# A change to a kernel

A Trainium2 kernel in raw Bass. Each change is traced through the code before it is run; then its result is given, and at the end why.

## The inputs

From the reference program:

~~~python
kernel_name = 'mk_conv_preact_d2_conv_nchw8_71512b'
_drawn_inputs = setup_inputs
def setup_inputs(seed: int = 0):
    np.random.seed(seed)
    _w = jnp.asarray
    def _rec_inputs():
        import jax
        import jax.numpy as jnp
        _gk = jax.random.key(seed)
        x = -9.629e-05 + 1 * jax.random.normal(jax.random.fold_in(_gk, 1), (8, 8, 1024, 1024), jnp.float32)
        return x
    x = _rec_inputs()
    def _L0_conv_setup():
        import jax, jax.numpy as jnp
        import numpy as np
        import math
        B, C_IN, C_OUT = (32, 8, 8)
        H, W = (1024, 1024)
        KH, KW = (3, 3)
        STRIDE = 1
        PAD = 1
        key = jax.random.key(seed)
        k1, k2, k3 = jax.random.split(key, 3)
        stdv = math.sqrt(1.0 / (C_IN * KH * KW))
        x = jax.random.normal(k1, (B, C_IN, H, W), dtype=jnp.float32)
        weight = jax.random.uniform(k2, (C_OUT, C_IN, KH, KW), dtype=jnp.float32, minval=-stdv, maxval=stdv)
        bias = jax.random.uniform(k3, (C_OUT,), dtype=jnp.float32, minval=-stdv, maxval=stdv)
        return {'input': x, 'weight': weight, 'bias': bias}
    _L0_conv_all = _L0_conv_setup()
    _L0_conv_in = {k: v for k, v in _L0_conv_all.items() if k in ('weight', 'bias', )}
    del _L0_conv_all
    def _L1_conv_setup():
        import jax, jax.numpy as jnp
        import numpy as np
        key = jax.random.key(seed)
        k1, k2, k3 = jax.random.split(key, 3)
        x = jax.random.normal(k1, (16, 8, 1024, 1024), dtype=jnp.float32)
        weight = jax.random.normal(k2, (8, 8, 3, 3), dtype=jnp.float32) * 0.1
        bias = jax.random.normal(k3, (8,), dtype=jnp.float32) * 0.1
        return {'x': x, 'weight': weight, 'bias': bias}
    _L1_conv_all = _L1_conv_setup()
    _L1_conv_in = {k: v for k, v in _L1_conv_all.items() if k in ('weight', 'bias', )}
    del _L1_conv_all
    return {
        "x": x,
        "L0_conv_weight": _L0_conv_in["weight"],
        "L0_conv_bias": _L0_conv_in["bias"],
        "L1_conv_weight": _L1_conv_in["weight"],
        "L1_conv_bias": _L1_conv_in["bias"],
    }
def setup_inputs(seed=0):
    import zlib
    import numpy as np
    out = dict(_drawn_inputs(seed))
    spreads = {}
    factors = {}
    for name, (base, spread) in spreads.items():
        noise = np.random.default_rng([zlib.crc32(name.encode()), seed]).standard_normal(out[name].shape)
        drawn = base * np.exp(spread * noise) if base else spread * noise
        out[name] = jnp.asarray(drawn.astype(out[name].dtype))
    for name, factor in factors.items():
        out[name] = (out[name] * factor).astype(out[name].dtype)
    return out
~~~

## The kernel

This version passes the check below. Lines that stand in the diff are not repeated here, as marked.

~~~python
from contextlib import ExitStack
import concourse.bass as bass
from concourse import mybir
F32 = mybir.dt.float32
ALU = mybir.AluOpType
ACT = mybir.ActivationFunctionType
AX_X = mybir.AxisListType.X
P = 128
CH = 8
IMAGES = 8
SIDE = 1024
GROUPS = 4
GROUP_CH = CH // GROUPS
GROUP_SIZE = GROUP_CH * SIDE * SIDE
EPS = 1e-5
BANK = 512
KW = 3
ROWS = P // CH
HALF = P // 2
TILE = P // 4
BLOCKS = SIDE // ROWS
UNITS = BLOCKS // 2
TRIP = 4
TRIPS = UNITS // TRIP
SLOTS = 2 * TRIP
LAST_SLOT = SLOTS - 1
PASSES = 2 * IMAGES
MAIN, ABOVE = range(2)
QUARTERS = P // TILE
HALVES = SIDE // BANK
RING = 4
EVICTS = 3
FREE = 6
STAT_ROWS = 256
# ... lines 35 to 42 stand in the diff
MEETS = (((0, 0, 2, 0), (1, 1, 3, 0), (2, 2, 3, 0), (3, 3, 3, 0)), ((2, 0, 0, 2), (3, 0, 1, 1)))
BANDS = 2 * QUARTERS * sum(len(m) for m in MEETS)
def stat_at(g):
    return [i for i in range(STATS) if STAT_UNITS[i] == g]
# ... lines 47 to 53 stand in the diff
        def sb(name, shape, dt=F32):
            return ctx.enter_context(nc.sbuf_tensor(name, shape, dt))
        def sem(name):
            return ctx.enter_context(nc.semaphore(name))
        x_tile = sb("x_tile", [P, SLOTS, SIDE + 2])
        out_tile = sb("out_tile", [P, RING, 2, SIDE])
        stat_tile = sb("stat_tile", [P, STAT_SLOTS, STAT_PARTS * BANK])
        head = sb("head", [P, SIDE])
        pad_row = sb("pad_row", [P, SIDE])
        zeros = sb("zeros", [P, SIDE])
# ... lines 64 to 102 stand in the diff
        stat_loaded = [sem(f"stat_loaded{s}") for s in range(STAT_SLOTS)]
        stat_used = sem("stat_used")
        unit_begun, results_seen = sem("unit_begun"), sem("results_seen")
        sums_begun = sem("sums_begun")
        rows_wanted, rows_asked = sem("rows_wanted"), sem("rows_asked")
        half_added, conv_done = sem("half_added"), sem("conv_done")
        evicted, mid_taken = sem("evicted"), sem("mid_taken")
# ... lines 110 to 116 stand in the diff
        def units_through(n, g):
            return 2 * UNITS * n + (g + 1)
        def blocks_through(n, g):
            return 16 * (2 * TRIPS * n + (g // TRIP + 1))
        def stores_before(n, g):
            return 32 * (2 * UNITS // RING * n + g // RING)
        def evicts_through(n, g, parts):
            return EVICTS * 2 * UNITS * n + (EVICTS * g + parts + FREE)
        block = ctx.enter_context(nc.Block())
        @block.sync
        def _(sp):
            def load_stat(n, i, used):
                s = i % STAT_SLOTS
                if used is not None:
# ... lines 131 to 138 stand in the diff
                               2 * UNITS * n + 1)
                    sp.sem_inc(rows_wanted)
                    load_stat(n + 1, i, STATS * n + (STATS + i + 1 - STAT_SLOTS))
            for i in range(STAT_SLOTS):
                load_stat(0, i, None)
            for i in range(STAT_SLOTS, STATS):
                load_stat(0, i, i + 1 - STAT_SLOTS)
            with sp.Fori(0, IMAGES - 1) as n:
                image(n)
            for s in range(RING):
# ... lines 149 to 158 stand in the diff
                made[0] += 1
                instruction.then_inc(constants, 1)
                pool.wait_ge(constants, made[0])
            pool.wait_ge(constants, 1)
# ... lines 163 to 180 stand in the diff
                if layer == 0:
                    to = mid[bass.ds(n, 1), CH * row:CH * (row + ROWS), :].rearrange("n a w -> (n a) w")
                else:
                    to = out_by_row[row:row + ROWS, bass.ds(n, 1)].rearrange("r n c w -> r (n c) w")
                pool.wait_ge(evicted, evicts_through(n, g, EVICTS if i else 1))
                pool.sem_inc(results_seen)
                pool.dma_start(to, out_tile[:, g % RING, i]).then_inc(stored[g % RING], 16)
# ... lines 188 to 194 stand in the diff
                    for i in range(2):
                        store(n, g, i)
        @block.scalar
# ... lines 198 to 203 stand in the diff
                r, lo, hi, tap = met
                act.dma_start(band[start + CH * r:start + CH * (r + 1), layer, kind, :,
                                   CH * lo:CH * (hi + 1)],
                              taps[layer, :, :, CH * tap:CH * (tap + hi - lo + 1)]) \
                   .then_inc(setup_loaded, 16)
            for layer in range(2):
                for q in range(QUARTERS):
                    for kind in (MAIN, ABOVE):
                        for met in MEETS[kind]:
                            load_taps(layer, kind, TILE * q, met)
            def rows_of(layer, n, first, rows):
                if layer == 0:
                    return x_by_row[first:first + rows, bass.ds(n, 1)].rearrange("r n c w -> r (n c) w")
                return mid[bass.ds(n, 1), CH * first:CH * (first + rows), :] \
                    .rearrange("n a w -> (n a) w")
            def load_block(layer, n, b):
                first = ROWS * b + 1
                rows = ROWS - 1 if b == BLOCKS - 1 else ROWS
                act.dma_start(x_tile[0:CH * rows, b % SLOTS, 1:SIDE + 1],
                             rows_of(layer, n, first, rows)).then_inc(rows_loaded[b % SLOTS], 16)
            def load_head(layer, n):
                act.dma_start(head[P - CH:P, :], rows_of(layer, n, 0, 1)).then_inc(head_loaded, 16)
            def load_last_pad(layer, n):
                act.wait_ge(pad_row_filled, 2 * n + (layer + 1))
                act.sem_inc(rows_asked)
                act.dma_start(x_tile[P - CH:P, LAST_SLOT, 1:SIDE + 1], pad_row[0:CH, :]) \
                    .then_inc(last_pad_loaded, 16)
            def load_next(n, g, last_image):
                layer, u = divmod(g, UNITS)
                if g == UNITS:
                    for s in range(RING):
                        act.wait_ge(stored[s], stores_before(n, UNITS + s))
                        act.sem_inc(rows_asked)
                if g == UNITS - TRIP:
                    for s in range(RING):
                        act.wait_ge(stored[s], stores_before(n, UNITS - TRIP - RING + s))
                        act.sem_inc(rows_asked)
                if layer == 1 and u == 0 and not last_image:
                    load_head(0, n + 1)
                if layer == 0 and u == RING:
                    act.wait_ge(stored[0], stores_before(n, RING))
                    act.sem_inc(rows_asked)
                    load_head(1, n)
                def load(to, of):
                    at = g + to
                    if at // UNITS < 2:
                        load_block(at // UNITS, n, 2 * (at % UNITS) + of)
                    elif not last_image:
                        load_block(0, n + 1, 2 * (at % UNITS) + of)
                if (g + TRIP - 1) % UNITS == UNITS - 1:
                    load_last_pad(layer, n)
                    load(TRIP, 0)
                    act.wait_ge(last_pad_loaded, 32 * n + 16 * (layer + 1))
                    act.sem_inc(rows_asked)
                    load(TRIP - 1, 1)
                else:
                    load(TRIP - 1, 1)
                    load(TRIP, 0)
            def evict(n, g, first_image, last_image):
                layer, u = divmod(g, UNITS)
                slot, parity = g % RING, g % 2
                act.wait_ge(conv_done, units_through(n, g))
                if g >= RING or not first_image:
                    act.wait_ge(stored[slot], stores_before(n, g))
                if layer == 0 and u >= RING:
                    act.wait_ge(mid_taken, UNITS * n + (u - RING + 1))
                if layer == 1 and u < RING:
                    act.wait_ge(mid_taken, UNITS * n + (UNITS + u - RING + 1))
                act.activation(out_tile[:, slot, 0], conv[:, parity, 0], ACT.Identity,
                               bias=bias[:, 0:1]).then_inc(evicted, 1)
                act.activation(out_tile[HALF:P, slot, 1], conv[0:HALF, parity, 1], ACT.Identity,
                               bias=bias[0:HALF, 0:1]).then_inc(evicted, 1)
# ... lines 276 to 286 stand in the diff
            for b in range(LAST_SLOT):
                load_block(0, 0, b)
            image(0, first_image=True)
            with act.Fori(1, IMAGES - 1) as n:
                image(n)
            image(IMAGES - 1, last_image=True)
        @block.tensor
        def _(pe):
            def sums(p):
# ... lines 296 to 317 stand in the diff
            def columns_of(parity, i, quarter, c):
                column = TILE * ((quarter + 2 * i) % 4)
                return conv[column:column + TILE, parity, i, c * BANK:(c + 1) * BANK]
            def add(parity, j, c, kw):
                first, end = c == 0 and kw == 0, c == 1 and kw == KW - 1
                for i in range(2):
                    slot = 2 * j + i
                    for q in range(QUARTERS):
                        part = slice(TILE * q, TILE * (q + 1))
                        nc.tensor.matmul(columns_of(parity, i, q, c), wts[part, MAIN, kw],
                                         rows_of(TILE * q, TILE, slot, c, kw), start=first, stop=end)
                    for q in range(QUARTERS):
                        above = (q - 1) % QUARTERS
                        part = slice(TILE * above, TILE * (above + 1))
                        last = nc.tensor.matmul(columns_of(parity, i, q, 1 - c), wts[part, ABOVE, kw],
                                                rows_of(TILE * above, TILE,
                                                        slot if q else (slot - 1) % SLOTS, 1 - c, kw),
                                                start=first, stop=end)
                return last
            def convolve(p, t, j):
                parity = j % 2
                for i in range(2):
                    pe.wait_ge(rows_loaded[2 * j + i], 16 * (TRIPS * p + t) + 16)
                pe.wait_ge(evicted, EVICTS * (UNITS * p + TRIP * t) + (EVICTS * (j - 1) + FREE))
                pe.sem_inc(unit_begun)
                for kw in range(KW):
                    last = add(parity, j, 0, kw)
                last.then_inc(half_added, 1)
                pe.wait_ge(half_added, UNITS * p + TRIP * t + (j + 1))
                pe.sem_inc(unit_begun)
                for kw in range(KW):
                    last = add(parity, j, 1, kw)
                last.then_inc(conv_done, 1)
            pe.wait_ge(setup_loaded, SETUP)
            pe.wait_ge(constants, CONSTANTS)
            with pe.Fori(0, PASSES) as p:
                sums(p)
                pe.wait_ge(pads_written, p + 1)
                pe.wait_ge(wts_ready, p + 1)
                pe.sem_inc(unit_begun)
                with pe.Fori(0, TRIPS) as t:
                    for j in range(TRIP):
# ... lines 360 to 366 stand in the diff
                return instruction.then_inc(chain, 1)
            def wait_for_all():
                dve.wait_ge(chain, begun[0] + steps[0])
            def take_x(n, i, turn):
                s = i % STAT_SLOTS
                dve.wait_ge(stat_loaded[s], 16 * (n * (STATS // STAT_SLOTS) + turn))
                for q in range(STAT_PARTS):
                    last = dve.bn_stats(bn_x[:, i * STAT_PARTS + q, :],
                                        stat_tile[:, s, q * BANK:(q + 1) * BANK])
                last.then_inc(stat_used, 1)
            def take_mid(n, u):
                for i in range(2):
                    dve.wait_ge(evicted, evicts_through(n, u, EVICTS if i else 1))
                    for h in range(HALVES):
# ... lines 381 to 487 stand in the diff
            wait_for_all()
# ... lines 489 to 495 stand in the diff
                        last = dve.bn_stats(
                            bn_x[:, bass.ds(k * (STAT_SLOTS * STAT_PARTS) + (s * STAT_PARTS + q), 1), :]
                            .rearrange("p a b -> p (a b)"),
# ... lines 499 to 504 stand in the diff
            image(IMAGES - 1, True)
def _taps(weight, np):
    return np.transpose(np.asarray(weight)[:, :, ::-1, :], (1, 3, 2, 0)).reshape(CH, KW, -1)
def _group_sums(np):
    channel, row = np.arange(P) % CH, np.arange(P) // CH
    same = (channel[:, None] // GROUP_CH) == (channel[None, :] // GROUP_CH)
    inner = (row >= 1) & (row <= ROWS - 2)
    parts = (same / (ROWS * GROUP_CH), same * inner[:, None] / GROUP_SIZE,
             same * (row == 0)[:, None] / GROUP_SIZE,
             same * (row == ROWS - 1)[:, None] / GROUP_SIZE)
    return np.ascontiguousarray(np.stack(parts, axis=1), dtype=np.float32)
def kernel(x, L0_conv_weight, L0_conv_bias, L1_conv_weight, L1_conv_bias):
    import numpy as np
    import concourse.bacc as bacc
    from concourse.bass_utils import run_bass_kernel_spmd
    biases = np.stack([np.asarray(L0_conv_bias), np.asarray(L1_conv_bias)], axis=1)
    arrays = {
        "x_dram": np.ascontiguousarray(x),
        "taps_dram": np.ascontiguousarray(np.stack([_taps(L0_conv_weight, np),
                                                    _taps(L1_conv_weight, np)])),
        "bias_dram": np.ascontiguousarray(np.tile(biases, (ROWS, 1))),
        "group_sums_dram": _group_sums(np),
    }
    nc = bacc.Bacc("TRN2", target_bir_lowering=False, num_devices=1)
    args = [nc.dram_tensor(name, a.shape, mybir.dt.from_np(a.dtype), kind="ExternalInput").ap()
            for name, a in arrays.items()]
    out = nc.dram_tensor("out_dram", (IMAGES, CH, SIDE, SIDE), F32, kind="ExternalOutput").ap()
    conv_preact_blocks(nc, *args, out)
    result = run_bass_kernel_spmd(nc, [arrays], core_ids=[0])
    return result.results[0]["out_dram"]
~~~

## The check

Each version is built for the chip and then run in the instruction-level simulator with its race detector on. The run must end, and the outputs must be finite and agree with the reference within bounds. A version can fail by a data race, a semaphore race, a deadlock, NaN or inf, wrong values, a read of memory that it has not written, or a refusal by the build. The simulator fills memory that was never written with NaN and refuses most reads of bytes that still belong to an earlier tile.

## Change 1, to the kernel above

~~~diff
--- before.py
+++ after.py
@@ -35,8 +35,13 @@
 STATS = CH * SIDE // STAT_ROWS
 STAT_SLOTS = 4
 STAT_PARTS = STAT_ROWS * SIDE // P // BANK
-PER_GROUP = STATS * STAT_PARTS // GROUPS
-MID_PARTS = UNITS * 2 * HALVES
+STAT_PAIRS = STAT_ROWS // CH // 2
+PARTS = UNITS * 2 * HALVES
+LATE = 2
+LATE_PARTS = LATE * 2 * HALVES
+SPLIT_AT = (0, PARTS - LATE_PARTS, PARTS)
+SHARES = (1 - LATE / UNITS, LATE / UNITS)
+assert STATS * STAT_PARTS == PARTS and STAT_PARTS == 2 * HALVES
 STAT_UNITS = sorted(list(range(0, 60, 2)) + [31, 33])
 STAT_AHEAD = 2
 assert len(STAT_UNITS) == STATS
@@ -47,7 +52,7 @@
 def conv_preact_blocks(nc: bass.Bass, x: bass.AP, taps: bass.AP, bias_in: bass.AP,
                        group_sums: bass.AP, out: bass.AP):
     mid = nc.dram_tensor("mid_dram", (IMAGES, SIDE * CH, SIDE), F32).ap()
-    x_rows = x.rearrange("n c h w -> (n c h) w")
+    x_by_pair = x.rearrange("n c (h a) w -> h n c (a w)", a=2)
     x_by_row = x.rearrange("n c h w -> h n c w")
     out_by_row = out.rearrange("n c h w -> h n c w")
     with ExitStack() as ctx:
@@ -64,39 +69,38 @@
         one = sb("one", [P, TILE])
         ones = sb("ones", [P, SLOTS, 2])
         band = sb("band", [P, 2, 2, KW, TILE])
-        ident = sb("ident", [P, 2, TILE])
+        ident = sb("ident", [P, 2, KW, TILE])
         is_first = sb("is_first", [P, 1])
         is_above = sb("is_above", [P, 1])
+        of_layer = sb("of_layer", [P, 2])
         same_group = sb("same_group", [P, P])
+        sum_parts = sb("sum_parts", [P, 2, P])
+        taps_in = sb("taps_in", [P, KW * KW * CH])
+        tap_sum = sb("tap_sum", [P, CH])
+        sum_taps = sb("sum_taps", [P, P])
         bias_col = sb("bias_col", [P, 2])
-        own_group = sb("own_group", [P, GROUPS])
-        mid_group = sb("mid_group", [P, GROUPS])
-        average = sb("average", [P, P])
         wts = sb("wts", [P, 2, KW, TILE])
-        plain = sb("plain", [P, 2, KW, TILE])
         bias = sb("bias", [P, 1])
-        bn_x = sb("bn_x", [P, STATS * STAT_PARTS, 6])
-        bn_mid = sb("bn_mid", [P, MID_PARTS, 6])
-        mv_x = sb("mv_x", [P, GROUPS, 2])
-        mv_mid = sb("mv_mid", [P, 2])
-        share = sb("share", [P, GROUPS])
-        mean = sb("mean", [P, GROUPS])
-        shift = sb("shift", [P, GROUPS])
-        var = sb("var", [P, GROUPS])
-        root = sb("root", [P, GROUPS])
-        rstd = sb("rstd", [P, GROUPS])
-        newton = sb("newton", [P, GROUPS])
-        picked = sb("picked", [P, 2, GROUPS])
+        bn_x = sb("bn_x", [P, PARTS, 6])
+        bn_mid = sb("bn_mid", [P, PARTS, 6])
+        mv = sb("mv", [P, 2, 2])
+        shift = sb("shift", [P, 2])
+        share = sb("share", [P, 2])
+        var = sb("var", [P, 1])
+        root = sb("root", [P, 1])
+        rstd = sb("rstd", [P, 1])
+        newton = sb("newton", [P, 1])
         own_mean = sb("own_mean", [P, 1])
         own_rstd = sb("own_rstd", [P, 1])
         taken = sb("taken", [P, 1])
         above = sb("above", [P, 1])
         conv = ctx.enter_context(nc.psum_tensor("conv", [P, 2, 2, SIDE], F32))
         setup_loaded = sem("setup_loaded")
-        SETUP = 16 * (BANDS + 2)
+        SETUP = 16 * (BANDS + 4)
         bands_zeroed = sem("bands_zeroed")
         constants = sem("constants")
-        CONSTANTS = 1 + 2 * QUARTERS + 2 + 2
+        CONSTANTS = 1 + 2 * QUARTERS + 2 + 2 + 2 + 2 * ROWS
+        tap_sums = sem("tap_sums")
         rows_loaded = [sem(f"rows_loaded{s}") for s in range(SLOTS)]
         head_loaded, last_pad_loaded = sem("head_loaded"), sem("last_pad_loaded")
         stored = [sem(f"stored{s}") for s in range(RING)]
@@ -110,7 +114,7 @@
         mean_share, mean_summed = sem("mean_share"), sem("mean_summed")
         var_share, var_summed, var_read = sem("var_share"), sem("var_summed"), sem("var_read")
         root_done = sem("root_done")
-        mean_known, pad_row_filled = sem("mean_known"), sem("pad_row_filled")
+        mean_known, above_known, pad_row_filled = sem("mean_known"), sem("above_known"), sem("pad_row_filled")
         taken_known, bias_summed = sem("taken_known"), sem("bias_summed")
         pads_written, wts_ready = sem("pads_written"), sem("wts_ready")
         chain = sem("chain")
@@ -131,8 +135,8 @@
                     sp.wait_ge(stat_used, used)
                     sp.sem_inc(rows_wanted)
                 sp.dma_start(stat_tile[:, s],
-                             x_rows[bass.ds((n * STATS + i) * STAT_ROWS, STAT_ROWS), :]
-                             .rearrange("(p a) w -> p (a w)", p=P)).then_inc(stat_loaded[s], 16)
+                             x_by_pair[STAT_PAIRS * i:STAT_PAIRS * (i + 1), bass.ds(n, 1)]
+                             .rearrange("h n c w -> h (n c) w")).then_inc(stat_loaded[s], 16)
             def image(n):
                 for i in range(STATS):
                     sp.wait_ge(conv_done, units_through(n, STAT_UNITS[i] - 1) if STAT_UNITS[i] else
@@ -149,10 +153,11 @@
                 sp.wait_ge(stored[s], stores_before(IMAGES - 1, 2 * UNITS + s))
         @block.gpsimd
         def _(pool):
-            pool.memset(ident[:, :, :], 0.0)
+            pool.memset(ident[:, :, :, :], 0.0)
+            pool.memset(of_layer[:, :], 0.0)
+            pool.memset(sum_taps[:, :], 0.0)
             pool.memset(is_first[:, :], 0.0)
             pool.memset(is_above[:, :], 0.0)
-            pool.memset(average[:, :], 1.0 / P)
             pool.memset(one[:, :], 1.0).then_inc(constants, 1)
             made = [1]
             def alone(instruction):
@@ -163,18 +168,27 @@
             for q in range(QUARTERS):
                 part = slice(TILE * q, TILE * (q + 1))
                 for kind, moved in ((MAIN, CH), (ABOVE, -3 * CH)):
-                    alone(pool.affine_select(ident[part, kind], one[part, :], [[-1, TILE]],
+                    alone(pool.affine_select(ident[part, kind, 1], one[part, :], [[-1, TILE]],
                                              ALU.is_equal, 0.0, moved, 1))
             part = slice(P - TILE, P)
             alone(pool.affine_select(is_first[part, :], one[part, 0:1], [[0, 1]],
                                      ALU.is_ge, 0.0, -3 * CH, 1))
             alone(pool.affine_select(is_above[part, :], one[part, 0:1], [[0, 1]],
                                      ALU.is_ge, 0.0, 3 * CH - 1, -1))
+            for layer in range(2):
+                part = slice(TILE * layer, TILE * (layer + 1))
+                alone(pool.affine_select(of_layer[part, layer:layer + 1], one[part, 0:1], [[0, 1]],
+                                         ALU.is_ge, 0.0, CH - 1, -1))
             pool.wait_ge(setup_loaded, SETUP)
-            alone(pool.tensor_scalar(own_group[:, :], same_group[:, 0:CH:GROUP_CH],
-                                     float(ROWS * GROUP_CH), 0.0, ALU.mult, ALU.add))
-            alone(pool.tensor_scalar(mid_group[:, :], same_group[:, 0:CH:GROUP_CH],
-                                     float(ROWS * GROUP_CH * GROUPS), 0.0, ALU.mult, ALU.add))
+            for late in range(2):
+                alone(pool.tensor_scalar(sum_parts[:, late], same_group[:, :], SHARES[late], 0.0,
+                                         ALU.mult, ALU.add))
+            pool.wait_ge(tap_sums, 2)
+            for layer in range(2):
+                part = slice(TILE * layer, TILE * layer + CH)
+                for r in range(ROWS):
+                    alone(pool.tensor_scalar(sum_taps[part, CH * r:CH * (r + 1)], tap_sum[part, :],
+                                             -1.0, 0.0, ALU.mult, ALU.add))
             def store(n, g, i):
                 layer, u = divmod(g, UNITS)
                 row = ROWS * (2 * u + i)
@@ -188,7 +202,7 @@
             with pool.Fori(0, IMAGES) as n:
                 for g in range(2 * UNITS):
                     if g % UNITS == 0:
-                        pool.wait_ge(mean_known, 2 * n + (g // UNITS + 1))
+                        pool.wait_ge(wts_ready, 2 * n + (g // UNITS + 1))
                         pool.sem_inc(results_seen)
                         pool.tensor_scalar(pad_row[0:CH, :], zeros[0:CH, :], own_mean[0:CH, 0:1],
                                            None, ALU.add).then_inc(pad_row_filled, 1)
@@ -198,6 +212,9 @@
         def _(act):
             act.dma_start(bias_col[:, :], bias_in).then_inc(setup_loaded, 16)
             act.dma_start(same_group[:, :], group_sums[:, 0, :]).then_inc(setup_loaded, 16)
+            for layer in range(2):
+                act.dma_start(taps_in[TILE * layer:TILE * layer + CH, :],
+                              taps[layer].rearrange("c k t -> c (k t)")).then_inc(setup_loaded, 16)
             act.sem_inc(evicted, FREE)
             act.wait_ge(bands_zeroed, 1)
             def load_taps(layer, kind, start, met):
@@ -276,11 +293,24 @@
                 act.activation(out_tile[0:HALF, slot, 1], conv[HALF:P, parity, 1], ACT.Identity,
                                bias=bias[HALF:P, 0:1]).then_inc(evicted, 1)
                 load_next(n, g, last_image)
+            def begin(n, layer):
+                p = 2 * n + layer
+                act.wait_ge(mean_known, p + 1)
+                act.activation(x_tile[:, :, 0:SIDE + 2:SIDE + 1], ones[:, :, :], ACT.Identity,
+                               scale=own_mean[:, 0:1])
+                act.wait_ge(var_read, p + 1)
+                act.activation(root[:, :], var[:, :], ACT.Sqrt).then_inc(root_done, 1)
+                part = slice(P - TILE, P)
+                act.wait_ge(above_known, p + 1)
+                act.sem_inc(rows_asked)
+                act.wait_ge(head_loaded, 16 * (p + 1))
+                act.activation(x_tile[part, LAST_SLOT, 1:SIDE + 1], head[part, :], ACT.Identity,
+                               bias=above[part, 0:1], scale=is_first[part, 0:1]) \
+                   .then_inc(pads_written, 1)
+                act.wait_ge(wts_ready, p + 1)
             def image(n, first_image=False, last_image=False):
                 for layer in range(2):
-                    act.wait_ge(var_read, 2 * n + (layer + 1))
-                    act.activation(root[:, :], var[:, :], ACT.Sqrt).then_inc(root_done, 1)
-                    act.wait_ge(wts_ready, 2 * n + (layer + 1))
+                    begin(n, layer)
                     for u in range(UNITS):
                         evict(n, layer * UNITS + u, first_image, last_image)
             load_head(0, 0)
@@ -296,22 +326,21 @@
                 pe.wait_ge(evicted, EVICTS * UNITS * p + (FREE - EVICTS))
                 pe.wait_ge(mean_share, p + 1)
                 pe.sem_inc(unit_begun)
-                nc.tensor.matmul(conv[:, 0, 0, 0:GROUPS], average[:, :], share[:, :], start=True,
-                                 stop=True).then_inc(mean_summed, 1)
+                for late in range(2):
+                    last = nc.tensor.matmul(conv[:, 0, 0, 0:1], sum_parts[:, late], mv[:, late, 0:1],
+                                            start=(late == 0), stop=(late == 1))
+                last.then_inc(mean_summed, 1)
                 pe.wait_ge(var_share, p + 1)
                 pe.sem_inc(unit_begun)
-                nc.tensor.matmul(conv[:, 0, 0, 0:GROUPS], average[:, :], share[:, :], start=True,
-                                 stop=True).then_inc(var_summed, 1)
+                for late in range(2):
+                    last = nc.tensor.matmul(conv[:, 0, 0, 0:1], sum_parts[:, late],
+                                            share[:, late:late + 1], start=(late == 0),
+                                            stop=(late == 1))
+                last.then_inc(var_summed, 1)
                 pe.wait_ge(taken_known, p + 1)
                 pe.sem_inc(unit_begun)
-                for j in range(QUARTERS):
-                    for kind in (MAIN, ABOVE):
-                        for kw in range(KW):
-                            last = nc.tensor.matmul(
-                                conv[TILE * j:TILE * (j + 1), 0, 0, GROUPS:GROUPS + 1],
-                                plain[0:TILE, kind, kw], taken[0:TILE, :],
-                                start=(kind == MAIN and kw == 0), stop=(kind == ABOVE and kw == KW - 1))
-                last.then_inc(bias_summed, 1)
+                nc.tensor.matmul(conv[:, 0, 0, 1:2], sum_taps[:, :], taken[:, :], start=True,
+                                 stop=True).then_inc(bias_summed, 1)
             def rows_of(first, rows, slot, c, kw):
                 at = c * BANK + kw
                 return x_tile[first:first + rows, slot, at:at + BANK]
@@ -360,7 +389,7 @@
                         convolve(p, t, j)
         @block.vector
         def _(dve):
-            AT_START, FOR_IMAGE = 1, 26
+            AT_START, FOR_IMAGE = 1, 15
             begun, steps = [0], [0]
             def after_all(instruction):
                 steps[0] += 1
@@ -381,107 +410,81 @@
                         last = dve.bn_stats(bn_mid[:, (2 * u + i) * HALVES + h, :],
                                             out_tile[:, u % RING, i, h * BANK:(h + 1) * BANK])
                 last.then_inc(mid_taken, 1)
-            def mean_shares(layer):
-                if layer == 0:
-                    for g in range(GROUPS):
-                        last = dve.bn_aggr(mv_x[:, g, :],
-                                           bn_x[:, g * PER_GROUP:(g + 1) * PER_GROUP, :]
-                                           .rearrange("p a b -> p (a b)"))
-                    after_all(last)
-                    wait_for_all()
-                    dve.tensor_copy(share[:, :], mv_x[:, :, 0]).then_inc(mean_share, 1)
-                else:
-                    after_all(dve.bn_aggr(mv_mid[:, :], bn_mid[:, :, :].rearrange("p a b -> p (a b)")))
-                    wait_for_all()
-                    dve.tensor_scalar(share[:, :], mid_group[:, :], mv_mid[:, 0:1], None, ALU.mult) \
-                       .then_inc(mean_share, 1)
-            def var_shares(p, layer):
+            def take_mid_late(n, u):
+                dve.wait_ge(conv_done, units_through(n, u))
+                for i in range(2):
+                    for h in range(HALVES):
+                        last = dve.bn_stats(bn_mid[:, (2 * u + i) * HALVES + h, :],
+                                            conv[:, u % 2, i, h * BANK:(h + 1) * BANK])
+                last.then_inc(mid_taken, 1)
+            def aggregate(bn, late):
+                return dve.bn_aggr(mv[:, late, :], bn[:, SPLIT_AT[late]:SPLIT_AT[late + 1], :]
+                                   .rearrange("p a b -> p (a b)"))
+            def sums_of(n, layer):
+                p = 2 * n + layer
                 dve.wait_ge(mean_summed, p + 1)
-                after_all(dve.tensor_copy(mean[:, :], conv[:, 0, 0, 0:GROUPS]))
-                wait_for_all()
-                if layer == 0:
-                    after_all(dve.tensor_tensor(shift[:, :], mv_x[:, :, 0], mean[:, :], ALU.subtract))
-                else:
-                    after_all(dve.tensor_scalar(shift[:, :], mean[:, :], mv_mid[:, 0:1], None,
-                                                ALU.subtract))
+                after_all(dve.tensor_copy(own_mean[:, :], conv[:, 0, 0, 0:1]))
+                wait_for_all()
+                dve.sem_inc(mean_known)
+                after_all(dve.tensor_scalar(shift[:, :], mv[:, :, 0], own_mean[:, 0:1], None,
+                                            ALU.subtract))
                 wait_for_all()
                 after_all(dve.tensor_tensor(shift[:, :], shift[:, :], shift[:, :], ALU.mult))
                 wait_for_all()
-                if layer == 0:
-                    dve.tensor_tensor(share[:, :], shift[:, :], mv_x[:, :, 1], ALU.add) \
-                       .then_inc(var_share, 1)
-                else:
-                    dve.scalar_tensor_tensor(share[:, :], shift[:, :], mv_mid[:, 1:2],
-                                             mid_group[:, :], ALU.add, ALU.mult) \
-                       .then_inc(var_share, 1)
-            def variance(p):
+                dve.tensor_tensor(share[:, :], shift[:, :], mv[:, :, 1], ALU.add) \
+                   .then_inc(var_share, 1)
+                dve.tensor_tensor(above[:, :], own_mean[:, :], is_above[:, :], ALU.mult) \
+                   .then_inc(above_known, 1)
                 dve.wait_ge(var_summed, p + 1)
-                dve.tensor_scalar(var[:, :], conv[:, 0, 0, 0:GROUPS], EPS, None, ALU.add) \
+                dve.tensor_scalar(var[:, :], conv[:, 0, 0, 0:1], EPS, None, ALU.add) \
                    .then_inc(var_read, 1)
-            def make_weights(p, layer):
-                dve.tensor_tensor(picked[:, 0], own_group[:, :], mean[:, :], ALU.mult)
                 dve.wait_ge(root_done, p + 1)
                 after_all(dve.reciprocal(rstd[:, :], root[:, :]))
                 wait_for_all()
-                dve.tensor_reduce(own_mean[:, :], picked[:, 0], AX_X, ALU.add).then_inc(mean_known, 1)
-                after_all(dve.tensor_tensor(newton[:, :], rstd[:, :], rstd[:, :], ALU.mult))
-                wait_for_all()
-                after_all(dve.tensor_tensor(newton[:, :], newton[:, :], var[:, :], ALU.mult))
-                wait_for_all()
-                dve.tensor_scalar(taken[:, :], own_mean[:, :], -1.0, None, ALU.mult)
+                after_all(dve.scalar_tensor_tensor(newton[:, :], rstd[:, :], var[:, 0:1], rstd[:, :],
+                                                   ALU.mult, ALU.mult))
+                wait_for_all()
                 after_all(dve.tensor_scalar(newton[:, :], newton[:, :], -0.5, 1.5, ALU.mult, ALU.add))
                 wait_for_all()
-                after_all(dve.tensor_tensor(rstd[:, :], rstd[:, :], newton[:, :], ALU.mult))
-                wait_for_all()
-                after_all(dve.tensor_tensor(picked[:, 1], own_group[:, :], rstd[:, :], ALU.mult))
-                wait_for_all()
-                after_all(dve.tensor_reduce(own_rstd[:, :], picked[:, 1], AX_X, ALU.add))
-                wait_for_all()
-                dve.tensor_scalar(plain[:, :, :, :], band[:, layer], own_rstd[:, 0:1], None,
-                                  ALU.mult).then_inc(taken_known, 1)
-                after_all(dve.tensor_scalar(wts[:, :, :, :], band[:, layer], own_rstd[:, 0:1], None,
-                                            ALU.mult))
-                wait_for_all()
-                dve.tensor_tensor(wts[:, :, 1], wts[:, :, 1], ident[:, :], ALU.add)
-            def write_pads(p):
-                part = slice(P - TILE, P)
-                dve.tensor_tensor(above[:, :], own_mean[:, :], is_above[:, :], ALU.mult)
-                dve.tensor_scalar(x_tile[:, :, 0:SIDE + 2:SIDE + 1], ones[:, :, :],
-                                  own_mean[:, 0:1], None, ALU.mult)
-                after_all(dve.engine_nop())
-                wait_for_all()
-                dve.wait_ge(head_loaded, 16 * (p + 1))
-                dve.tensor_scalar(x_tile[part, LAST_SLOT, 1:SIDE + 1], head[part, :],
-                                  is_first[part, 0:1], above[part, 0:1], ALU.mult, ALU.add) \
-                   .then_inc(pads_written, 1)
-            def make_bias(p, layer):
+                after_all(dve.tensor_tensor(own_rstd[:, :], rstd[:, :], newton[:, :], ALU.mult))
+                wait_for_all()
+                dve.scalar_tensor_tensor(taken[:, :], own_mean[:, :], own_rstd[:, 0:1],
+                                         of_layer[:, layer:layer + 1], ALU.mult, ALU.mult) \
+                   .then_inc(taken_known, 1)
+                dve.scalar_tensor_tensor(wts[:, :, :, :], band[:, layer], own_rstd[:, 0:1],
+                                         ident[:, :, :, :], ALU.mult, ALU.add)
                 dve.wait_ge(bias_summed, p + 1)
-                dve.tensor_scalar(bias[:, :], conv[:, 0, 0, GROUPS:GROUPS + 1],
-                                  bias_col[:, layer:layer + 1], None, ALU.add).then_inc(wts_ready, 1)
-            def sums_of(n, layer):
-                p = 2 * n + layer
-                mean_shares(layer)
-                var_shares(p, layer)
-                variance(p)
-                make_weights(p, layer)
-                write_pads(p)
-                make_bias(p, layer)
+                dve.tensor_scalar(bias[:, :], conv[:, 0, 0, 1:2], bias_col[:, layer:layer + 1], None,
+                                  ALU.add).then_inc(wts_ready, 1)
             def image(n, last_image):
                 begun[0] = FOR_IMAGE * n + AT_START
                 steps[0] = 0
-                dve.wait_ge(stat_used, STATS * n + STATS)
-                dve.sem_inc(sums_begun)
                 sums_of(n, 0)
                 for g in range(2 * UNITS):
-                    if g == UNITS:
+                    if g < UNITS - LATE:
+                        take_mid(n, g)
+                    elif g < UNITS:
+                        if g == UNITS - LATE:
+                            dve.wait_ge(mid_taken, UNITS * n + (UNITS - LATE))
+                            dve.sem_inc(sums_begun)
+                            aggregate(bn_mid, 0)
+                        take_mid_late(n, g)
+                    if g == UNITS - 1:
                         dve.wait_ge(mid_taken, UNITS * n + UNITS)
                         dve.sem_inc(sums_begun)
+                        after_all(aggregate(bn_mid, 1))
+                        wait_for_all()
+                        dve.tensor_tensor(mv[:, 1, 0:1], mv[:, 1, 0:1], bias[:, :], ALU.add) \
+                           .then_inc(mean_share, 1)
                         sums_of(n, 1)
-                    if g < UNITS:
-                        take_mid(n, g)
                     if not last_image:
                         for i in stat_at(g - STAT_AHEAD):
                             take_x(n + 1, i, i // STAT_SLOTS + 1)
+                            if i == STATS - 1:
+                                dve.wait_ge(stat_used, STATS * n + 2 * STATS)
+                                dve.sem_inc(sums_begun)
+                                aggregate(bn_x, 0)
+                                aggregate(bn_x, 1).then_inc(mean_share, 1)
                 assert steps[0] == FOR_IMAGE, steps
             dve.memset(head[:, :], 0.0)
             after_all(dve.memset(band[:, :, :, :, :], 0.0))
@@ -489,7 +492,7 @@
             dve.engine_nop().then_inc(bands_zeroed, 1)
             dve.memset(zeros[:, :], 0.0)
             dve.memset(ones[:, :, :], 1.0)
-            with dve.Fori(0, STATS // STAT_SLOTS) as k:
+            with dve.Fori(0, STATS // STAT_SLOTS - 1) as k:
                 for s in range(STAT_SLOTS):
                     dve.wait_ge(stat_loaded[s], 16 * (k + 1))
                     for q in range(STAT_PARTS):
@@ -499,6 +502,18 @@
                             stat_tile[:, s, q * BANK:(q + 1) * BANK])
                     last.then_inc(stat_used, 1)
             dve.wait_ge(setup_loaded, SETUP)
+            for layer in range(2):
+                part = slice(TILE * layer, TILE * layer + CH)
+                dve.tensor_reduce(tap_sum[part, :],
+                                  taps_in[part, :].rearrange("p (k c) -> p c k", c=CH), AX_X, ALU.add) \
+                   .then_inc(tap_sums, 1)
+            for i in range(STATS - STAT_SLOTS, STATS):
+                if i == STATS - LATE:
+                    dve.wait_ge(stat_used, STATS - LATE)
+                    aggregate(bn_x, 0)
+                take_x(0, i, STATS // STAT_SLOTS)
+            dve.wait_ge(stat_used, STATS)
+            aggregate(bn_x, 1).then_inc(mean_share, 1)
             dve.wait_ge(constants, CONSTANTS)
             with dve.Fori(0, IMAGES - 1) as n:
                 image(n, False)
~~~

### Trace

1. The hunks in order.
- Constants: `PARTS`, `SPLIT_AT`, `SHARES`, `LATE`; `PER_GROUP` and `MID_PARTS` go.
- `x_by_pair` replaces `x_rows`.
- Buffers: `ident` gains KW; `of_layer`, `sum_parts`, `taps_in`, `tap_sum`, `sum_taps` and `mv` are new; `plain`, `average`, `picked` and others go. `SETUP` and `CONSTANTS` change; `tap_sums` and `above_known` are new.
- SP: another source for `stat_tile`.
- Pool: builds the new constants; `pad_row` now waits on `wts_ready`.
- ACT: loads `taps_in`; `begin` writes the x_tile pads, `root` and the head row.
- PE: two-matmul sums into `conv[:, 0, 0, 0:1]`; one bias matmul into column 1.
- DVE: `take_mid_late` reads PSUM; `aggregate`, a shorter `sums_of`, a new `image` order and a new start.

2. Sizes. BLOCKS = 64, UNITS = 32, STATS = 32, STAT_PARTS = 262144/128/512 = 4. PARTS = 32·2·2 = 128 = 32·4, and 4 = 2·HALVES, so the asserts hold. SPLIT_AT = (0, 120, 128). Two late units give 8 parts, and so do two late stat loads. SHARES = 30/32 and 2/32.

3. Does `x_by_pair` put the right channel on each partition? STAT_PAIRS = 16, so one load is [16, 8, 2048], partition 8·pair + c. Load i covers rows 32i to 32i+31 of all channels, and 32 loads cover 1024 rows. `same_group` goes by p % 8 with weight 1/32, so 32 partitions per group average correctly. It holds.

4. Counts. ACT's four setup DMAs are bias_col, same_group and two taps_in, matching `BANDS + 4`. Pool increments: 1 + 8 + 2 + 2 + 2 + 32 = 47, equal to `CONSTANTS`. DVE chain: `sums_of` has own_mean, shift, square, reciprocal, two newton steps and own_rstd, which is 7. Twice that plus one `after_all(aggregate(bn_mid, 1))` is 15 = FOR_IMAGE. AT_START stays 1.

5. Startup. The Fori runs 7 trips, 28 takes. `take_x(0, i, 8)` waits for 128 on each stat_loaded. At i = 30 stat_used must reach 30, and 28 + 2 takes supply it. Then 32, then aggregate with mean_share = 1. Pool waits `tap_sums` ≥ 2, which DVE raises before it waits on `constants`, so there is no cycle.

6. mean_share in images. Pass p needs p+1. Image n gives 2n+2 at g = 31. The last stat unit is 58, so i = 31 is taken at g = 60, after `sums_of(n, 1)`. There stat_used must reach 32n+64, which is the exact total, and mean_share becomes 2n+3. `mv` was last read before share and the PE sums finished. The last image omits this. The waits close.

7. Bias algebra. `_taps` is (in, kw, kh, out), so `"p (k c) -> p c k"` sums nine taps per output. sum_taps holds −S[i,o] at partitions 32·layer + i, repeated over 16 rows. `taken` is mean·rstd, masked by `of_layer` to the first 8 partitions of that block (base 7, multiplier −1, the same relative form as `is_above`). The matmul gives −Σ mean·rstd·S, as `plain` did. Every row of `sum_taps` has the memset and every row of `taken` is written, so no NaN enters. `ident[..., 1]` keeps the identity on the middle tap, and the combined `scalar_tensor_tensor` gives band·rstd + ident.

8. Late units. Units 30 and 31 read `conv[:, u % 2, i]` before the bias. For i = 1 the partitions are swapped by 64, which keeps p % 8, and only group sums matter. `mv[:, 1, 0:1] + bias` corrects the mean; the variance is unaffected. `bias` still holds layer 0, since it is rewritten only at the end of `sums_of(n, 1)`. Correct.

9. Does PE overwrite conv under DVE's late reads? Parity 0 is next written by the sums, after `mean_share`, which follows both late units. Parity 1 comes later still. PE working on unit 31 writes parity 1 while DVE reads unit 30 in parity 0. No write meets these reads.

10. Does ACT meet them? `evict` waits only `conv_done` and reads `conv[:, parity, ...]`. `take_mid_late` waits the same `conv_done`. Nothing orders the two reads of one bank and quadrant. The Trainium skill's PSUM page says that on silicon a ScalarE read with a VectorE read of one bank × quadrant raises PSUM_COLLISION. Both are reads, so there is no conflicting write and the bytes are unambiguous. Whether the simulator's detector counts read with read is not shown. This remains open.

11. ACT's pads. The first activation writes columns 0 and 1025 of all slots; row DMAs write 1:1025 only. `mean_known` follows a PE sum issued after the previous pass's matmuls, which complete in program order, so PE's reads are over. Slot 7 gets block 7 only after evict 0, so the head row is safe. Block 127 and the last pad landed before the final `conv_done`. `ones` precedes the DVE chain step. `pads_written` sits on the third activation, and ACT is FIFO. `head` is reloaded only after `conv_done` of this pass, which follows `pads_written`.

12. Write-after-read on small buffers. `bias`: PE's 96p+3 leaves the last evict open, but DVE has waited `root_done`, which ACT issues after that evict. `own_mean`: Pool's pad_row read is covered by `pad_row_filled`, waited by ACT at g = 28 or 60 before block 127, which PE needs. `above`, `var` and `root` close through pads_written, root_done and the next pass's sums.

13. PSUM small columns. DVE copies column 0 before `var_share`; var is read before `taken_known`. The bias start clears bits only, in a bank with no open sum. Evict of unit 31 uses parity 1 banks, so they differ from `conv[:, 0, 0]`.

14. Waiting cycles. ACT in `begin` waits for DVE, whose late takes need only `conv_done`. Evicts of layer 1 with u = 3 need mid_taken 32n+32, which is reached before `sums_of(n, 1)`. The stat loads before g = 31 need units already convolved. No cycle appears.

15. Weighing. Values, counts, first writes and DMA ordering close. The riskiest new access is `take_mid_late` reading `conv` beside `evict`. Its overwrite hazard is closed by `pe.wait_ge(mean_share, p + 1)`; the concurrent reads are closed by no line. A detector of conflicting accesses would accept two reads, while a strict bank check would report B. The forecast is a pass, with that as the main doubt.

Verdict before the run: it passes the check (chance of passing: 64 in 100).

### Result

The version failed with a data race.

~~~text
PsumBankConflict: PSUM bank conflict (core 0): DVE READ(conv) and the earlier Activation READ(conv) both use PSUM bank 0, partitions 0-31, and nothing orders them: the earlier instruction is Activation instruction #216 and engine DVE is only synchronized with Activation instructions through #213.
Prior Instruction I-2141 : ACT Activation wait:S[mid_taken]>=27 out=[dt.float32@out_tile_set+4096:[[8192, 128], [1, 1024]]] in=[dt.float32@conv_set:[[4096, 128], [1, 1024]], dt.float32@bias_set:[[1, 128], [1, 1]], 1, 0] func=ActivationFunctionType.Identity  update:S[evicted]++1
Current Instruction I-5380 : DVE BNStats wait:S[conv_done]>=R[DVE_tmp_5377] out=[dt.float32@bn_mid_set+720:[[768, 128], [1, 6]]] in=[dt.float32@conv_set:[[4096, 128], [1, 512]]] 
~~~

## Trying a fix

Step 10 names this pair. The prior Activation line's `mid_taken` 27 is evict u = 30; the current DVE line's `bn_mid_set+720` is part 120, unit 30, after only `conv_done`. Each read in `take_mid_late` has to wait for the evictions of its banks.

~~~diff
--- before.py
+++ after.py
@@ -414,4 +414,5 @@
                 dve.wait_ge(conv_done, units_through(n, u))
                 for i in range(2):
+                    dve.wait_ge(evicted, evicts_through(n, u, EVICTS if i else 1))
                     for h in range(HALVES):
                         last = dve.bn_stats(bn_mid[:, (2 * u + i) * HALVES + h, :],
~~~

For unit 30 the first wait is 97, which counts ACT's `i = 0` read; the second, 99, counts both `i = 1` halves. PE still waits for `mean_share` before reusing either parity. Evictions of units 30 and 31 need only `mid_taken` up to 28, given by `take_mid`, so no cycle is added. No count changes. The main doubt is a second fault after unit 30, in the layer 1 sums or the stat loads. Chance of passing: 85 in 100.

The patched version passed the check.

The pass confirms that ordering DVE's late reads behind ACT's evictions removes the conflict in the simulator; no run on a chip is shown. It cures the fault. "need only `mid_taken` up to 28" is too narrow: those evictions also wait on `conv_done` and `stored[slot]`. Neither of these waits for a late take, so there is still no cycle. Given up is the start of the late takes on `conv_done` alone, so DVE's overlap with ACT in the same banks; after the first wait DVE may still read the `i = 0` banks while ACT reads those of `i = 1`. `evict` could instead wait for these units' `mid_taken`, but that order was not run.

## Why change 1 failed

The deciding rule is the Trainium skill's PSUM page: two engines must not access one bank × quadrant together, reads against reads included. Before the change, `take_mid` read `out_tile` after waiting for `evicted`, and DVE read no unit's `conv` rows. On a chip that page measured ScalarE and VectorE reads colliding, with the error raised and mostly wrong data.

The trace in hindsight. Step 10 found the exact pair, then played it down with "Both are reads, so there is no conflicting write and the bytes are unambiguous". That assumed a race needs a write, which the page cited in the same step denies. Its "`evict` waits only `conv_done`" is also false: `evict` waits for `stored[slot]` and, in units 30 and 31, for `mid_taken` up to 28 as well. None of these waits orders it against the late reads. Step 15 admitted that "the concurrent reads are closed by no line" and still forecast a pass.

The code showed it before the run: `dve.wait_ge(conv_done, units_through(n, u))` and `act.wait_ge(conv_done, units_through(n, g))` wait for the same count, no other wait orders the two engines' reads of that unit, and the reads that follow share `conv[:, parity, 0]`.

Steps 11 and 12 also name a "block 127". `BLOCKS` is 1024 / 16 = 64, so each layer's last block is 63. The waits they argue from are unchanged by this.

The 15 chain steps and 47 constants recount correctly, and the patched version leaves both as they were.

To carry over. When a change moves a VectorE read from SBUF to a PSUM tensor that ScalarE also reads, look for a wait that separates the two engines per bank × quadrant. Two reads of one bank × quadrant by two engines, with nothing that orders them, are a bank conflict even with no write.
